# A change to a kernel

A Trainium2 kernel in raw Bass. Each change is traced through the code before it is run; then its result is given, and at the end why.

## The inputs

From the reference program:

~~~python
kernel_name = 'mk_gnn_resnorm_d2_gnn_r32_5ad580'
~~~

The reference program's inputs, by name, type and shape:

~~~text
x: float32 [3125, 64]
src: int32 [100000]
dst: int32 [100000]
edge_attr_16: float32 [100000, 16]
edge_type_4: int32 [100000]
L0_gnn_W1e: float32 [144, 64]
L0_gnn_b1e: float32 [64]
L0_gnn_W2e: float32 [64, 64]
L0_gnn_b2e: float32 [64]
L0_gnn_W1n: float32 [128, 64]
L0_gnn_b1n: float32 [64]
L0_gnn_W2n: float32 [64, 64]
L0_gnn_b2n: float32 [64]
L1_gnn_W0: float32 [4, 64, 64]
L1_gnn_root0: float32 [64, 64]
L1_gnn_b0: float32 [64]
L1_gnn_W1: float32 [4, 64, 64]
L1_gnn_root1: float32 [64, 64]
L1_gnn_b1: float32 [64]
L1_gnn_W2: float32 [4, 64, 64]
L1_gnn_root2: float32 [64, 64]
L1_gnn_b2: float32 [64]
~~~

## The kernel

This version passes the check below. Parts that the changes do not touch are left out, as marked.

~~~python
from contextlib import ExitStack
import concourse.bass as bass
from concourse import mybir
ALU = mybir.AluOpType
ACT = mybir.ActivationFunctionType
X_AXIS = mybir.AxisListType.X
F32 = mybir.dt.float32
BF16 = mybir.dt.bfloat16
I32 = mybir.dt.int32
U32 = mybir.dt.uint32
I16 = mybir.dt.int16
U16 = mybir.dt.uint16
P = 128
HID = 64
EPS = 1e-5
GT = 8
REC = HID + 4
ROW0, ROW1, PLACE, TYPE = HID, HID + 1, HID + 2, HID + 3
PER_BANK = 512 // REC
def gnn_kernel(nc, x, src, dst, edge_attr, edge_type, W1e, b1e, W2e, b2e, W1n, b1n, W2n, b2n,
               rel_w, rel_root, rel_b, out):
    N = x.shape[0]
    E, ED = edge_attr.shape
    R = rel_w[0].shape[0]
    NB = -(-N // P)
    NP = NB * P
    LAST = N - (NB - 1) * P
    EP = 125
    EC = E // EP
    EG = EC // GT
    TILES = (E + NB * (P - 1)) // P
    NG = -(-TILES // GT)
    QUADS = NG // 4
    GP = GT - 1
    LAST_TILES = TILES - (NG - 1) * GT
    BANKS = -(-NB // PER_BANK)
    CH = -(-NB // 4)
    LAYERS = 3
    assert EP * EC == E and EG % 2 == 0 and NG % 4 == 1 and GT * ED == P and R == 4
    recs = nc.dram_tensor("recs", [NG * GT * P, REC], F32, kind="Internal").ap()
    table0 = nc.dram_tensor("table0", [NP, HID], F32, kind="Internal").ap()
    table1 = nc.dram_tensor("table1", [NP * R, HID], F32, kind="Internal").ap()
    src_rows = nc.dram_tensor("src_rows", [NG, 2, P], I16, kind="Internal").ap()
    recs_by_group = recs.rearrange("(g p j) w -> p g (j w)", p=P, j=GT)
    tile_src = recs.rearrange("(g p j) w -> g p j w", p=P, j=GT)[:, :, :, ROW0:ROW0 + 1]
    def chunk(c):
        return range(4 * c, min(4 * c + 4, NB))
    with ExitStack() as ctx:
        def sb(name, shape, dt=F32):
            return ctx.enter_context(nc.sbuf_tensor(name, shape, dt))
        def ps(name, shape, dt=F32):
            return ctx.enter_context(nc.psum_tensor(name, shape, dt))
        def sem(name):
            return ctx.enter_context(nc.semaphore(name))
        ident = sb("ident", [P, P])
        ident_b = sb("ident_b", [P, P], BF16)
        ones = sb("ones", [P, P])
        before = sb("before", [P, P])
        iota_i = sb("iota_i", [P, P], I32)
# ... lines 60 to 76 left out
        b2n_c = sb("b2n_c", [HID, 1])
        w_rel = [sb(f"w_rel{l}", [HID, R + 1, HID]) for l in range(LAYERS)]
        b_rel = [sb(f"b_rel{l}", [P, HID]) for l in range(LAYERS)]
        xn = sb("xn", [P, NB, HID])
        x1 = sb("x1", [P, NB, HID])
        hn = sb("hn", [P, NB, HID])
        cat = sb("cat", [P, NP])
        dst_terms = sb("dst_terms", [P, BANKS, 512])
        terms_flat = dst_terms[:].rearrange("p a b -> p (a b)")
# ... lines 86 to 89 left out
        in_block = arena1[0:EP, 0:NB * EC // 2].bitcast(BF16).rearrange("p (k e) -> p k e", k=NB)
        y_rows = arena1[:, 0:NB * R * HID].rearrange("p (b w) -> p b w", b=NB)
        root = arena1[:, NB * R * HID:NB * (R + 1) * HID].rearrange("p (b w) -> p b w", b=NB)
        v = arena1[:, NB * (R + 1) * HID:NB * (R + 2) * HID].rearrange("p (b w) -> p b w", b=NB)
        weight = arena2[:, 0:NG * GT * R].rearrange("p (t r) -> p t r", r=R)
        def edge_row(k, dt=F32):
            return arena2[0:EP, k * EC:(k + 1) * EC].bitcast(dt)
# ... lines 97 to 137 left out
        def source_one_hot(l, s, m):
            if m == 0:
                return src_onehot[s]
            return src_onehot_early if l < LAYERS else src_onehot_late
        z = [sb(f"z{s}", [P, GT, HID]) for s in range(2)]
        src_cols = z[0][0:NG, 0:2 * P // HID, :].rearrange("g j f -> g (j f)").rearrange("g (m p) -> g m p", m=2)
# ... lines 144 to 151 left out
        sums_v = sums[:].rearrange("p (a b) -> p a b", a=BANKS)
        work = [ps(f"work{k}", [P, 512]) for k in range(4)]
        turned = work[0][:].bitcast(BF16)
        gathered_ps = [work[2 + s] for s in range(2)]
        def src_ps(l, s):
            return work[s if l > LAYERS else 1]
        def bank_blocks(c):
            return range(PER_BANK * c, min(PER_BANK * c + PER_BANK, NB))
        def bank_view(t, c, a, b):
            n = len(bank_blocks(c))
            return t[:, c, 0:n * REC].rearrange("p (i w) -> p i w", w=REC)[:, :, a:b]
# ... lines 163 to 173 left out
        dve_step = sem("dve_step")
        turn_mm = sem("turn_mm")
        turn_out = sem("turn_out")
        term_mm = sem("term_mm")
        src_terms_out = sem("src_terms_out")
        dst_terms_out = sem("dst_terms_out")
        table_stored = sem("table_stored")
        mean_ready = sem("mean_ready")
        mean_turned = sem("mean_turned")
        mean_t_out = sem("mean_t_out")
        agg_mm = sem("agg_mm")
        agg_out = sem("agg_out")
        hidden_mm = sem("hidden_mm")
        hidden_out = sem("hidden_out")
        delta_mm = sem("delta_mm")
        state_ready = sem("state_ready")
        back_mm = sem("back_mm")
        back_out = sem("back_out")
        var_ready = sem("var_ready")
        sd_ready = sem("sd_ready")
        normed = sem("normed")
        rel_mm = sem("rel_mm")
        y_out = sem("y_out")
        root_out = sem("root_out")
        layer_out = sem("layer_out")
        stored = sem("stored")
        counted = sem("counted")
        count_mm = sem("count_mm")
        off_ready = sem("off_ready")
        offsets_in = sem("offsets_in")
        ea_in = [sem(f"ea_in{s}") for s in range(2)]
        ea_turned = sem("ea_turned")
        ea_t_out = sem("ea_t_out")
        term_e_mm = sem("term_e_mm")
        rec_made = sem("rec_made")
        scatter_go = sem("scatter_go")
        rec_stored = [sem(f"rec_stored{s}") for s in range(2)]
        rec_loaded = [sem(f"rec_loaded{s}") for s in range(4)]
        rec_used = sem("rec_used")
        split_step = sem("split_step")
        split_ready = sem("split_ready")
        src_cols_in = sem("src_cols_in")
        src_rows_stored = sem("src_rows_stored")
        src_onehot_made = sem("src_onehot_made")
        src_gathered = sem("src_gathered")
# ... lines 219 to 233 left out
        def done(n, start=2):
            return n + 1 + start
        def reusable(n):
            return n + 1
        RECS = 4
        USES = [QUADS + 1, QUADS, QUADS, QUADS]
        def by_dma(l, u):
            return GP - 1 if (l < LAYERS and u == 3) or (l > LAYERS and u % 2) else GP
        def rows_of_four(l, s):
            return 16 * (by_dma(l, s) + by_dma(l, s + 2))
        def rows_of_layer(l, s):
            return rows_of_four(l, s) * QUADS + (16 * LAST_TILES if s == 0 else 0)
        def rows_landed(l, i, u, nt):
            before = sum(rows_of_layer(k, u % 2) for k in range(l)) + (16 * by_dma(l, u - 2) if u >= 2 else 0)
            return before + rows_of_four(l, u % 2) * i + 16 * min(nt, by_dma(l, u))
        def groups(eng, body):
            with eng.Fori(0, QUADS) as i:
                for u in range(4):
                    body(i, u, GP)
            body(QUADS, 0, LAST_TILES)
# ... lines 254 to 260 left out
                        body(i, u, GP)
                    ahead(i + (u + 1) // 4, (u + 1) % 4)
                    if not body_first:
                        body(i, u, GP)
            if before:
                before(QUADS, 0)
            body(QUADS, 0, LAST_TILES)
        block = ctx.enter_context(nc.Block())
        @block.sync
        def _(sp):
            for t, a in ((dst_i, dst), (src_i, src), (type_i, edge_type)):
                sp.dma_start(t, a.rearrange("(p e) -> p e", p=EP)).then_inc(edges_in, 16)
            sp.wait_ge(zeroed, 1)
            sp.dma_start(xn[:, 0:NB - 1, :],
                         x[0:(NB - 1) * P, :].rearrange("(b p) f -> p b f", p=P)).then_inc(x_in, 16)
            sp.dma_start(xn[0:LAST, NB - 1, :], x[(NB - 1) * P:N, :]).then_inc(x_in, 16)
            attr = edge_attr.rearrange("(p e) f -> p (e f)", p=EP)
            def load_attr(g, s):
                sp.wait_ge(ea_turned, g + 1)
                sp.dma_start(ea[s][:], attr[:, bass.ds(g * P, P)]).then_inc(ea_in[s], 16)
            def store_table0(l):
                sp.wait_ge(src_terms_out, CH * (l + 1))
                sp.dma_start(table0.rearrange("(b p) f -> p b f", p=P), hn[:]).then_inc(table_stored, 16)
            store_table0(0)
            sp.wait_ge(off_ready, 1)
            sp.dma_start(offsets[0:1, :], off_i[0:NG, :]).then_inc(offsets_in, 16)
            with sp.Fori(0, EG // 2) as i:
                for s in range(2):
                    load_attr(2 * i + s, s)
            for s in range(2):
                sp.wait_ge(rec_stored[s], 16 * GT * (EG // 2))
            for m in range(2):
                sp.dma_start(src_cols[:, m, :].unsqueeze(2), tile_src[:, :, GT - 1 - m, :],
                             allow_slow_non_contiguous=True).then_inc(src_cols_in, 16)
            sp.wait_ge(src_cols_cast, 1)
            sp.dma_start(src_rows, src_cols16).then_inc(src_rows_stored, 16)
            sp.wait_ge(src_rows_stored, 16)
            for l in range(2 * LAYERS):
                if 0 < l < LAYERS:
                    store_table0(l)
                if l >= LAYERS:
                    k = l - LAYERS
                    sp.wait_ge(y_out, NB * (k + 1))
                    sp.dma_start(table1.rearrange("(b p r) f -> p b (r f)", p=P, r=R),
                                 y_rows).then_inc(table_stored, 16)
                def load_group(i, u, nt, l=l):
                    g = 4 * i + u
                    sp.wait_ge(rec_used, done(l * NG + g - 4, RECS))
                    sp.dma_start(rec_in[u][:].rearrange("p j w -> p (j w)"),
                                 recs_by_group[:, bass.ds(g, 1), :].rearrange("p a w -> p (a w)")
                                 ).then_inc(rec_loaded[u], 16)
                    m = GT - by_dma(l, u)
                    sp.dma_start(src_in[u][:, 0:m, :], src_rows[bass.ds(g, 1), 0:m, :].to_broadcast([P, m, P])
                                 ).then_inc(rec_loaded[u], 16)
                groups(sp, load_group)
                if l == LAYERS:
                    sp.wait_ge(pair_zeroed, 1)
                    for k in range(1, LAYERS):
                        for m in range(2):
                            sp.dma_start(w_pair[m * HID:(m + 1) * HID, k - 1, 1 - m, :]
                                         .rearrange("i (r o) -> i r o", r=R),
                                         rel_w[k].rearrange("r i o -> i r o")).then_inc(pair_in, 16)
            sp.wait_ge(normed, 2)
            sp.dma_start(out[0:(NB - 1) * P, :].rearrange("(b p) f -> p b f", p=P),
                         hn[:, 0:NB - 1, :]).then_inc(stored, 16)
            sp.dma_start(out[(NB - 1) * P:N, :], hn[0:LAST, NB - 1, :]).then_inc(stored, 16)
            sp.wait_ge(stored, 32)
        @block.gpsimd
        def _(pool):
            pool.memset(ident[:], 0.0).then_inc(pool_step, 1)
            pool.memset(ones[:], 1.0).then_inc(pool_step, 1)
            pool.iota(iota_i[:], [[1, P]], base=0, channel_multiplier=0).then_inc(consts_made, 1)
            pool.iota(tile_i[:], [[1, GT]], base=0, channel_multiplier=GT).then_inc(consts_made, 1)
            pool.iota(node_i[:], [[P, NB]], base=0, channel_multiplier=1).then_inc(consts_made, 1)
            pool.wait_ge(pool_step, 2)
            pool.affine_select(out=ident[:], in_=ident[:], compare_op=ALU.not_equal, fill=1.0,
                               base=0, pattern=[[-1, P]], channel_multiplier=1).then_inc(consts_made, 1)
            pool.affine_select(out=before[:], in_=ones[:], compare_op=ALU.is_gt, fill=0.0,
                               base=0, pattern=[[1, P]], channel_multiplier=-1).then_inc(consts_made, 1)
            pool.wait_ge(recs_blank, 16)
            with pool.Fori(0, EG // 2) as i:
                for s in range(2):
                    pool.wait_ge(rec_made, 3 * (2 * i + s) + 9)
                    pool.sem_inc(scatter_go, 1)
                    for j in range(GT):
                        pool.indirect_dma_start(
                            recs, bass.IndirectOffsetOnAxis(ap=addr_out[s][:, j:j + 1].bitcast(U32), axis=0),
                            rec_out[s][:, j, :], None).then_inc(rec_stored[s], 16)
            for l in range(2 * LAYERS):
                pool.wait_ge(table_stored, 16 * (l + 1))
                table = table0 if l < LAYERS else table1
                field = ROW0 if l < LAYERS else ROW1
                def gather(i, u, nt, l=l):
                    n = l * NG + 4 * i + u
                    s = u % 2
                    pool.wait_ge(rec_used, done(n - 2, RECS))
                    pool.wait_ge(rec_loaded[u], 32 * (l * USES[u] + i + 1))
                    pool.sem_inc(gather_go, 1)
                    for j in range(min(nt, by_dma(l, u))):
                        pool.indirect_dma_start(
                            rows[s][:, j, :], None, table,
                            bass.IndirectOffsetOnAxis(ap=rec_in[u][:, j, field:field + 1].bitcast(U32), axis=0)
                        ).then_inc(rows_in[s], 16)
                groups(pool, gather)
        @block.scalar
        def _(act):
            act.wait_ge(zeroed, 1)
            for i in range(GT):
                act.dma_start(we8[ED * i:ED * (i + 1), i, :], W1e[2 * HID:2 * HID + ED, :]).then_inc(weights_in, 16)
            act.dma_start(w_ab[:, 0:HID], W1e[0:HID, :]).then_inc(weights_in, 16)
            act.dma_start(w_ab[:, HID:2 * HID], W1e[HID:2 * HID, :]).then_inc(weights_in, 16)
# ... lines 372 to 377 left out
            act.dma_start(b2n_c[:], b2n.rearrange("(f a) -> f a", a=1)).then_inc(weights_in, 16)
            act.dma_start(recs_by_group, no_edge[:].rearrange("p j w -> p (j w)").unsqueeze(1)
                          .to_broadcast([P, NG, GT * REC])).then_inc(recs_blank, 16)
            for l in range(LAYERS):
                act.dma_start(w_rel[l][:, 0:R, :], rel_w[l].rearrange("r i o -> i r o")).then_inc(rel_in, 16)
                act.dma_start(w_rel[l][:, R, :], rel_root[l]).then_inc(rel_in, 16)
                act.dma_start(b_rel[l][:], rel_b[l].partition_broadcast(P)).then_inc(rel_in, 16)
            def turn_state(t):
                for c in range(CH):
                    w = P * len(chunk(c))
                    act.wait_ge(turn_mm, CH * t + c + 1)
                    act.copy(cat[0:HID, 512 * c:512 * c + w], work[c % 2][0:HID, 0:w]).then_inc(turn_out, 1)
            def source_terms(l):
                for c in range(CH):
                    n = len(chunk(c))
                    act.wait_ge(term_mm, CH * l + c + 1)
                    act.copy(hn[:, 4 * c:4 * c + n, :],
                             work[c % 4][:, 0:P * n].rearrange("p (b w) -> p b w", b=n)[:, :, 0:HID]
                             ).then_inc(src_terms_out, 1)
            turn_state(0)
            source_terms(0)
            for q in (ea_t_out, onehot_out, onehot_t_out):
                act.sem_inc(q, 2)
            with act.Fori(0, EG // 2) as i:
                for s in range(2):
                    g = 2 * i + s
                    act.wait_ge(ea_turned, done(g))
                    act.wait_ge(term_e_mm, reusable(g))
                    act.copy(ea_t[s][:], work[s][:, 0:EP]).then_inc(ea_t_out, 1)
            for l in range(2 * LAYERS):
                if 0 < l < LAYERS:
                    source_terms(l)
                if l >= LAYERS:
# ... lines 411 to 416 left out
                    for b in range(NB):
                        act.wait_ge(rel_mm, NB * k + b + 1)
                        act.copy(y_rows[:, b, :], work[b % 4][:, 0:R * HID]).then_inc(y_out, 1)
                def one_hots(i, u, l=l):
                    n = l * NG + 4 * i + u
                    s = u % 2
                    if l <= LAYERS:
                        act.wait_ge(onehot_turned, done(n))
                        act.wait_ge(terms_gathered, reusable(n))
                        act.copy(onehot_t[s].rearrange("p j n -> p (j n)"), turned).then_inc(onehot_t_out, 1)
                    act.wait_ge(onehot_made, done(n))
                    act.wait_ge(summed, reusable(n))
                    act.copy(onehot[s][:], onehot_b[s][:]).then_inc(onehot_out, 1)
                def messages(i, u, nt, l=l):
                    n = l * NG + 4 * i + u
                    s = u % 2
                    if l >= LAYERS:
                        m = n - LAYERS * NG
                        act.wait_ge(src_turned, m + 1)
                        act.wait_ge(terms_gathered, reusable(n))
                        h = HID * (GT - by_dma(l, u))
                        act.copy(src_t[s][0:h, :], gathered_ps[s][0:h, HID:HID + P]).then_inc(src_t_out, 1)
                    if l < LAYERS:
                        act.wait_ge(z_ready, done(n))
                        act.activation(msg[s][:, :, 0:HID], z[s][:], ACT.Silu).then_inc(msg_ready, 1)
                staged_groups(act, one_hots, messages, body_first=l >= LAYERS)
                if l < LAYERS:
                    for c in range(CH):
                        w = P * len(chunk(c))
                        act.wait_ge(mean_turned, CH * l + c + 1)
                        act.copy(mean_t[:, 512 * c:512 * c + w], work[c % 2][0:HID + 1, 0:w]).then_inc(mean_t_out, 1)
                    for c in range(CH):
                        w = P * len(chunk(c))
                        act.wait_ge(agg_mm, CH * l + c + 1)
                        act.copy(cat[HID:P, 512 * c:512 * c + w], work[2 + c % 2][HID:P, 0:w]).then_inc(agg_out, 1)
                    for c in range(CH):
                        w = P * len(chunk(c))
                        act.wait_ge(hidden_mm, CH * l + c + 1)
                        act.activation(hidden[:, 512 * c:512 * c + w], work[c % 2][0:HID, 0:w], ACT.Silu,
                                       bias=b1n_c[:, 0:1]).then_inc(hidden_out, 1)
            act.wait_ge(var_ready, 2)
# ... lines 458 to 460 left out
        def _(pe):
# ... lines 462 to 464 left out
            def turn_state(t, nodes):
                for c in range(CH):
                    if c >= 2:
                        pe.wait_ge(turn_out, CH * t + c - 1)
                    for m, b in enumerate(chunk(c)):
                        ins = pe.transpose(work[c % 2][0:HID, m * P:(m + 1) * P], nodes[:, b, :], ident[:])
                    ins.then_inc(turn_mm, 1)
            def terms(l):
                for c in range(CH):
                    if c >= 4:
                        pe.wait_ge(src_terms_out, CH * l + c - 3)
                        pe.wait_ge(dst_terms_out, CH * l + c - 3)
                    for m, b in enumerate(chunk(c)):
                        ins = pe.matmul(work[c % 4][:, m * P:(m + 1) * P], cat[0:HID, b * P:(b + 1) * P],
                                        w_ab[:], start=True, stop=True)
                    ins.then_inc(term_mm, 1)
            turn_state(0, xn)
            pe.wait_ge(turn_out, CH)
            pe.wait_ge(counted, 1)
            pe.matmul(work[0][0:EP, 0:NB], before[0:EP, 0:EP], count[:], start=True, stop=True)
            pe.matmul(work[1][:, 0:NB], ones[0:EP, :], count[:], start=True, stop=True).then_inc(count_mm, 1)
            pe.wait_ge(dve_step, RANKED)
            pe.wait_ge(weights_in, 16 * (GT + 9))
            terms(0)
            pe.wait_ge(src_terms_out, CH)
            pe.wait_ge(dst_terms_out, CH)
            for q in (ea_turned, term_e_mm, onehot_turned, src_gathered, terms_gathered, summed):
                pe.sem_inc(q, 2)
            with pe.Fori(0, EG // 2) as i:
                for s in range(2):
                    g = 2 * i + s
                    pe.wait_ge(ea_in[s], 16 * (i + 1))
                    pe.wait_ge(ea_t_out, reusable(g))
                    pe.transpose(work[s][:, 0:EP], ea[s][:], ident[0:EP, 0:EP]).then_inc(ea_turned, 1)
                    pe.wait_ge(ea_t_out, done(g))
                    pe.wait_ge(rec_made, 3 * g + 1)
                    pe.matmul(work[2 + s][0:EP, :], ea_t[s][:], we8[:].rearrange("p i f -> p (i f)"),
                              start=True, stop=True).then_inc(term_e_mm, 1)
            pe.wait_ge(offsets_in, 16)
            pe.wait_ge(consts_cast, 1)
            pe.wait_ge(rec_made, 3 * EG + 6)
            for l in range(2 * LAYERS):
                if 0 < l < LAYERS:
                    pe.wait_ge(state_ready, CH * l)
                    terms(l)
                if l < LAYERS:
                    pe.wait_ge(src_terms_out, CH * (l + 1))
                    pe.wait_ge(dst_terms_out, CH * (l + 1))
                if l >= LAYERS:
                    k = l - LAYERS
                    if k == 0:
                        pe.wait_ge(rel_in, 16 * 3 * LAYERS)
                        pe.wait_ge(state_ready, CH * LAYERS)
                        for c in range(-(-NB // 8)):
                            if c >= 2:
                                pe.wait_ge(back_out, c - 1)
                            for m, b in enumerate(range(8 * c, min(8 * c + 8, NB))):
                                ins = pe.transpose(work[c % 2][:, m * HID:(m + 1) * HID],
                                                   cat[0:HID, b * P:(b + 1) * P], ident[0:HID, 0:HID])
                            ins.then_inc(back_mm, 1)
                        pe.wait_ge(normed, 1)
                    else:
                        pe.wait_ge(layer_out, k)
                        pe.wait_ge(pair_in, 16 * 2 * (LAYERS - 1))
                    turn_state(1 + k, x1 if k == 0 else hn)
                    pe.wait_ge(turn_out, CH * (2 + k))
                    for b in range(NB):
                        if b >= 4:
                            pe.wait_ge(y_out, NB * k + b - 3)
                            pe.wait_ge(root_out, NB * k + b - 3)
                        pe.matmul(work[b % 4][:, 0:(R + 1) * HID], cat[0:HID, b * P:(b + 1) * P],
                                  w_rel[k][:].rearrange("i r o -> i (r o)"), start=True, stop=True).then_inc(rel_mm, 1)
                    pe.wait_ge(y_out, NB * (k + 1))
                    pe.wait_ge(root_out, NB * (k + 1))
                pe.wait_ge(split_ready, l + 1)
                for a in range(BANKS):
                    pe.matmul(sums_v[:, a, :], zeros_b[:, 0:P], zeros_b[:], start=True, stop=True)
                def turn_one_hots(g, u, l=l):
                    n = l * NG + g
                    s = u % 2
                    if l > LAYERS:
                        return
                    pe.wait_ge(onehot_made, done(n))
                    pe.wait_ge(onehot_t_out, done(n - 1))
                    for j in range(GT):
                        ins = pe.transpose(turned[:, j * P:(j + 1) * P], onehot_b[s][:, j, :], ident_b[:])
                    ins.then_inc(onehot_turned, 1)
                def gather_sources(g, u, l=l):
                    n = l * NG + g
                    s = u % 2
                    pe.wait_ge(src_onehot_made, done(n))
                    pe.wait_ge(src_out, done(n - 1) if l <= LAYERS else reusable(n))
                    for m in range(GT - by_dma(l, u)):
                        source_nodes = source_one_hot(l, s, m)
                        for b in range(NB):
                            ins = pe.matmul(src_ps(l, s)[:, m * 3 * HID:(m + 1) * 3 * HID], source_nodes[:, b, :],
                                            src_split[:, b, :, :].rearrange("p k f -> p (k f)"),
                                            start=(b == 0), stop=(b == NB - 1))
                    ins.then_inc(src_gathered, 1)
                def tile_offsets(g):
                    loads[0] += 1
                    regs = [pe.alloc_register(f"off{loads[0]}_{j}") for j in range(GT)]
                    pe.load(regs, offsets[0:1, bass.ds(GT * g, GT)])
                    return regs, [pe.snap(r, min_val=0, max_val=512 * (BANKS - 1) + REC * (PER_BANK - 1))
                                  for r in regs]
                def gather_terms(g, u, l=l):
# ... lines 571 to 575 left out
                    if l <= LAYERS:
                        pe.wait_ge(onehot_t_out, done(n))
                        a, w = (0, HID) if l < LAYERS else (HID, R)
                        for j in range(GT):
                            ins = pe.matmul(gathered_ps[s][:, j * w:(j + 1) * w], onehot_t[s][:, j, :],
                                            terms_flat[:, bass.ds(off[j] + a, w)], start=True, stop=True)
                        for r in regs:
                            pe.free_register(r)
                    if l < LAYERS:
                        ins.then_inc(terms_gathered, 1)
                    else:
                        pe.wait_ge(src_out, done(n))
                        pe.transpose(gathered_ps[s][:, HID:HID + P], src_row[s][:], ident[:]).then_inc(src_turned, 1)
                def relate(g, u, l=l):
                    n = l * NG + g
                    s = u % 2
                    pe.wait_ge(src_t_out, n - LAYERS * NG + 1)
                    if by_dma(l, u) == GP:
                        pe.matmul(gathered_ps[s][:, R * HID:2 * R * HID], src_t[s][0:HID, :],
                                  w_rel[l - LAYERS][:, 0:R, :].rearrange("i r o -> i (r o)"),
                                  start=True, stop=True).then_inc(terms_gathered, 1)
                    else:
                        pe.matmul(gathered_ps[s][:], src_t[s][:],
                                  w_pair[:, l - LAYERS - 1, :, :].rearrange("i m w -> i (m w)"),
                                  start=True, stop=True).then_inc(terms_gathered, 1)
                def add_up(g, u, l=l):
                    n = l * NG + g
# ... lines 603 to 647 left out
                if l < LAYERS:
# ... lines 649 to 655 left out
                    for c in range(CH):
# ... lines 657 to 660 left out
                        pe.matmul(work[2 + c % 2][:, 0:w], w2e[:], mean_t[:, 512 * c:512 * c + w],
                                  start=True, stop=True).then_inc(agg_mm, 1)
                    for c in range(CH):
                        w = P * len(chunk(c))
# ... lines 665 to 667 left out
                        pe.matmul(work[c % 2][0:HID, 0:w], w1n[:], cat[:, 512 * c:512 * c + w],
                                  start=True, stop=True).then_inc(hidden_mm, 1)
                    for c in range(CH):
                        w = P * len(chunk(c))
# ... lines 672 to 674 left out
                        pe.matmul(work[2 + c % 2][0:HID, 0:w], w2n[:], hidden[:, 512 * c:512 * c + w],
                                  start=True, stop=True).then_inc(delta_mm, 1)
        @block.vector
        def _(dve):
            steps = [0]
            def step(ins):
                steps[0] += 1
                ins.then_inc(dve_step, 1)
                dve.wait_ge(dve_step, steps[0])
# ... lines 684 to 699 left out
            def destination_terms(l):
                for c in range(CH):
                    dve.wait_ge(src_terms_out, CH * l + c + 1)
                    for m, b in enumerate(chunk(c)):
                        at = REC * (b % PER_BANK)
                        ins = dve.tensor_copy(dst_terms[:, b // PER_BANK, at:at + HID],
                                              work[c % 4][:, m * P + HID:(m + 1) * P])
                    ins.then_inc(dst_terms_out, 1)
# ... lines 708 to 729 left out
            step(dve.tensor_tensor(passed[:], tile_f[:].unsqueeze(2).to_broadcast([P, GT, NB - 1]),
                                   tiles_end[:, 0:NB - 1].unsqueeze(1).to_broadcast([P, GT, NB - 1]), ALU.is_ge))
            step(dve.tensor_tensor(passed[:], passed[:],
                                   block_step[:].unsqueeze(1).to_broadcast([P, GT, NB - 1]), ALU.mult))
            step(dve.tensor_reduce(off_f[:], passed[:], X_AXIS, ALU.add))
            dve.tensor_copy(off_i[:], off_f[:]).then_inc(off_ready, 1)
            for k in range(NB):
                if k == NB // 2:
                    destination_terms(0)
                step(dve.tensor_tensor_scan(rank, ones_e[0:EP, :], in_block[:, k, :], first_slot[0:EP, k:k + 1],
                                            ALU.mult, ALU.add))
                step(dve.copy_predicated(slot_f, in_block[:, k, :].bitcast(U16), rank))
            step(dve.tensor_copy(slot_i, slot_f))
# ... lines 743 to 747 left out
            def make_records(g, i, s, first):
                dve.wait_ge(term_e_mm, done(g))
                if not first:
                    dve.wait_ge(rec_stored[s], 16 * GT * i)
                dve.tensor_tensor(rec_out[s][:, :, 0:HID],
                                  work[2 + s][0:EP, :].rearrange("p (j f) -> p j f", j=GT),
                                  b1e_all[0:EP, :].unsqueeze(1).to_broadcast([EP, GT, HID]),
                                  ALU.add).then_inc(rec_made, 1)
                dve.tensor_copy(rec_out[s][:, :, HID:REC].bitcast(I32),
                                meta_i[:, bass.ds(GT * g, GT), :]).then_inc(rec_made, 1)
                dve.tensor_copy(addr_out[s][:], addr[:, bass.ds(GT * g, GT)]).then_inc(rec_made, 1)
            dve.sem_inc(rec_made, 6)
            for s in range(2):
                make_records(s, 0, s, True)
            with dve.Fori(1, EG // 2) as i:
                for s in range(2):
# ... lines 764 to 769 left out
            dve.tensor_copy(src_cols16, src_cols.bitcast(I32)).then_inc(src_cols_cast, 1)
            def split(nodes):
                step(dve.tensor_copy(src_split[:, :, 0, :], nodes))
                step(dve.tensor_tensor(v, nodes, src_split[:, :, 0, :], ALU.subtract))
                step(dve.tensor_copy(src_split[:, :, 1, :], v))
                step(dve.tensor_tensor(v, v, src_split[:, :, 1, :], ALU.subtract))
                dve.tensor_copy(src_split[:, :, 2, :], v).then_inc(split_ready, 1)
            def norm(t, res):
                step(dve.tensor_reduce(stat[:, 0, :], v, X_AXIS, ALU.add))
                step(dve.tensor_scalar(stat[:, 0, :], stat[:, 0, :], 1.0 / HID, None, ALU.mult))
                step(dve.tensor_tensor(v, v, stat[:, 0, :].unsqueeze(2).to_broadcast([P, NB, HID]), ALU.subtract))
                step(dve.tensor_tensor(res[:], v, v, ALU.mult))
                dve.tensor_reduce(stat[:, 1, :], res[:], X_AXIS, ALU.add).then_inc(var_ready, 1)
                dve.wait_ge(sd_ready, t)
                step(dve.reciprocal(stat[:, 3, :], stat[:, 2, :]))
                dve.tensor_tensor(res[:], v, stat[:, 3, :].unsqueeze(2).to_broadcast([P, NB, HID]),
                                  ALU.mult).then_inc(normed, 1)
            for l in range(2 * LAYERS):
                if 0 < l < LAYERS:
                    destination_terms(l)
                if l >= LAYERS:
                    k = l - LAYERS
                    if k == 0:
                        for c in range(-(-NB // 8)):
                            n = min(8, NB - 8 * c)
                            dve.wait_ge(back_mm, c + 1)
                            dve.tensor_tensor(v[:, 8 * c:8 * c + n, :],
                                              work[c % 2][:, 0:n * HID].rearrange("p (b f) -> p b f", b=n),
                                              xn[:, 8 * c:8 * c + n, :], ALU.add).then_inc(back_out, 1)
                        dve.wait_ge(back_out, -(-NB // 8))
                        norm(1, x1)
                        dve.memset(w_pair, 0.0).then_inc(pair_zeroed, 1)
                        dve.wait_ge(rel_in, 16 * 3 * LAYERS)
                    for b in range(NB):
                        dve.wait_ge(y_out, NB * k + b + 1)
                        dve.tensor_tensor(root[:, b, :], work[b % 4][:, R * HID:(R + 1) * HID], b_rel[k][:],
                                          ALU.add).then_inc(root_out, 1)
                dve.wait_ge(src_terms_out, CH * min(l + 1, LAYERS))
                split(hn[:] if l != LAYERS else x1[:])
                def one_hots(i, u, l=l):
                    n = l * NG + 4 * i + u
                    s = u % 2
                    rec = rec_in[u]
                    dve.wait_ge(rec_loaded[u], 32 * (l * USES[u] + i + 1))
                    if l <= LAYERS:
                        dve.wait_ge(onehot_turned, reusable(n))
                    dve.wait_ge(onehot_out, reusable(n))
                    for j in range(GT):
                        ins = dve.tensor_scalar(onehot_b[s][:, j, :], iota_b[:], rec[:, j, PLACE:PLACE + 1], None,
                                                ALU.is_equal)
                    ins.then_inc(onehot_made, 1)
                    if l <= LAYERS:
                        source_one_hots(i, u)
                def source_one_hots(i, u, l=l):
                    n = l * NG + 4 * i + u
                    s = u % 2
                    dve.wait_ge(rec_loaded[u], 32 * (l * USES[u] + i + 1))
                    dve.wait_ge(src_gathered, reusable(n))
                    for m in range(GT - by_dma(l, u)):
                        ins = dve.tensor_tensor(source_one_hot(l, s, m),
                                                src_in[u][:, m:m + 1, :].to_broadcast([P, NB, P]), node_grid[:],
                                                ALU.is_equal)
                    ins.then_inc(src_onehot_made, 1)
                def source_sum(i, u, l=l):
                    m = GT - by_dma(l, u)
                    n = l * NG + 4 * i + u
                    s = u % 2
                    dve.wait_ge(src_gathered, done(n))
                    if l >= LAYERS:
                        dve.wait_ge(terms_gathered, reusable(n))
                    dve.tensor_reduce(src_row[s][:, 0:m * HID].rearrange("p (m f) -> p m f", m=m),
                                      src_ps(l, s)[:, 0:m * 3 * HID].rearrange("p (m k f) -> p m f k", m=m, k=3),
                                      X_AXIS, ALU.add).then_inc(src_out, 1)
                def messages(i, u, nt, l=l):
                    n = l * NG + 4 * i + u
                    s = u % 2
                    rec = rec_in[u]
                    types = rec[:, :, TYPE:TYPE + 1].to_broadcast([P, GT, R])
                    type_row = iota_r[:].unsqueeze(1).to_broadcast([P, GT, R])
                    dve.wait_ge(summed, reusable(n))
                    if l < LAYERS:
# ... lines 851 to 854 left out
                        nd = by_dma(l, u)
                        dve.tensor_tensor(z[s][:, 0:nd, :], rows[s][:, 0:nd, :], rec[:, 0:nd, 0:HID], ALU.add)
                        dve.wait_ge(src_out, done(n))
                        for m in range(GT - nd):
                            ins = dve.tensor_tensor(z[s][:, GT - 1 - m, :], src_row[s][:, m * HID:(m + 1) * HID],
                                                    rec[:, GT - 1 - m, 0:HID], ALU.add)
                        ins.then_inc(rec_used, 1)
                        dve.wait_ge(terms_gathered, done(n))
                        dve.wait_ge(rec_used, done(n, RECS))
                        dve.tensor_tensor(z[s][:], z[s][:], gathered_ps[s][:].rearrange("p (j f) -> p j f", j=GT),
                                          ALU.add).then_inc(z_ready, 1)
                    else:
                        k = l - LAYERS
                        m = 4 * (n - LAYERS * NG)
# ... lines 869 to 883 left out
                        dve.tensor_tensor(rows_by_type,
# ... lines 885 to 887 left out
                                          ALU.mult).then_inc(z_ready, 1)
                        dve.tensor_reduce(share[s][:], slots, X_AXIS, ALU.add).then_inc(share_step, 1)
                        dve.wait_ge(z_ready, done(n))
                        dve.tensor_reduce(msg[s][:, nd:GT, 0:HID],
                                          rows_by_type.rearrange("p (m r) f -> p m f r", r=R),
                                          X_AXIS, ALU.add).then_inc(share_step, 1)
                        dve.wait_ge(share_step, m + 3)
                        dve.wait_ge(rows_in[s], rows_landed(l, i, u, nt))
# ... lines 896 to 900 left out
                def group(i, u, nt):
                    if nt == GP:
                        one_hots(i + (u + 1) // 4, (u + 1) % 4)
                        if not (isinstance(i, int) and i == QUADS - 1 and u == 3):
                            source_one_hots(i + (u + 2) // 4, (u + 2) % 4)
                        source_sum(i + (u + 1) // 4, (u + 1) % 4)
                    messages(i, u, nt)
# ... lines 908 to 921 left out
                if l < LAYERS:
# ... lines 923 to 943 left out
                    for c in range(CH):
# ... lines 945 to 947 left out
                        dve.scalar_tensor_tensor(out=at, in0=work[2 + c % 2][0:HID, 0:w], scalar=b2n_c[:, 0:1],
                                                 in1=at, op0=ALU.add, op1=ALU.add).then_inc(state_ready, 1)
                else:
                    to = v if k == LAYERS - 1 else hn[:]
# ... lines 952 to 956 left out
                    if k < LAYERS - 1:
                        dve.tensor_scalar(hn[:], hn[:], 0.0, None, ALU.max).then_inc(layer_out, 1)
                    else:
                        step(dve.tensor_tensor(v, v, x1[:], ALU.add))
                        norm(2, hn)
RANKED = 11
_L0 = ['L0_gnn_' + n for n in ('W1e', 'b1e', 'W2e', 'b2e', 'W1n', 'b1n', 'W2n', 'b2n')]
_INS = ['x', 'src', 'dst', 'edge_attr_16', 'edge_type_4'] + _L0 + [
    f'L1_gnn_{n}{l}' for n in ('W', 'root', 'b') for l in range(3)]
def kernel(**inputs):
# ... lines 967 to 972 left out
    for name in _INS:
        a = _np.ascontiguousarray(inputs[name])
        arrays[f"in_{name}_dram"] = a
        args.append(nc.dram_tensor(f"in_{name}_dram", a.shape, _mybir.dt.from_np(a.dtype), kind="ExternalInput").ap())
    out = nc.dram_tensor("out_0_dram", args[0].shape, _mybir.dt.float32, kind="ExternalOutput").ap()
# ... lines 978 to 981 left out
~~~

## The check

Each version is built for the chip and then run in the instruction-level simulator with its race detector on. The run must end, and the outputs must be finite and agree with the reference within bounds. A version can fail by a data race, a semaphore race, a deadlock, NaN or inf, wrong values, a read of memory that it has not written, or a refusal by the build. The simulator fills memory that was never written with NaN and refuses most reads of bytes that still belong to an earlier tile. The race detector takes semaphore waits and drains, with what follows from them, as order. Queue order serves between TensorE's matmuls and transposes, except in the row-tile case below; on another engine it does not order a compute instruction's write after an earlier compute instruction's read, whatever the distance. It also counts as data races, when nothing orders them, two engines on one PSUM bank and 32-partition quadrant, reads included; two matmuls from different row tiles of one tiling mode into one bank and quadrant; and two Pool instructions in which different Q7 cores both read or both write the same 16 partitions, the cores being counted from each operand's start partition. A wait on an engine's compute instruction covers its earlier compute instructions. Most reads of SBUF or PSUM bytes last written under another tensor's name are refused, padding included.

## Change 1, to the kernel above

~~~diff
--- before.py
+++ after.py
@@ -35,6 +35,7 @@
     LAST_TILES = TILES - (NG - 1) * GT
     BANKS = -(-NB // PER_BANK)
     CH = -(-NB // 4)
+    ROOTS = -(-NB // 8)
     LAYERS = 3
     assert EP * EC == E and EG % 2 == 0 and NG % 4 == 1 and GT * ED == P and R == 4
     recs = nc.dram_tensor("recs", [NG * GT * P, REC], F32, kind="Internal").ap()
@@ -194,6 +195,7 @@
         normed = sem("normed")
         rel_mm = sem("rel_mm")
         y_out = sem("y_out")
+        root_mm = sem("root_mm")
         root_out = sem("root_out")
         layer_out = sem("layer_out")
         stored = sem("stored")
@@ -279,8 +281,11 @@
                 sp.wait_ge(ea_turned, g + 1)
                 sp.dma_start(ea[s][:], attr[:, bass.ds(g * P, P)]).then_inc(ea_in[s], 16)
             def store_table0(l):
-                sp.wait_ge(src_terms_out, CH * (l + 1))
-                sp.dma_start(table0.rearrange("(b p) f -> p b f", p=P), hn[:]).then_inc(table_stored, 16)
+                for c in range(CH):
+                    b, e = chunk(c)[0], chunk(c)[-1] + 1
+                    sp.wait_ge(src_terms_out, CH * l + c + 1)
+                    sp.dma_start(table0[b * P:e * P, :].rearrange("(b p) f -> p b f", p=P),
+                                 hn[:, b:e, :]).then_inc(table_stored, 16)
             store_table0(0)
             sp.wait_ge(off_ready, 1)
             sp.dma_start(offsets[0:1, :], off_i[0:NG, :]).then_inc(offsets_in, 16)
@@ -300,9 +305,11 @@
                     store_table0(l)
                 if l >= LAYERS:
                     k = l - LAYERS
-                    sp.wait_ge(y_out, NB * (k + 1))
-                    sp.dma_start(table1.rearrange("(b p r) f -> p b (r f)", p=P, r=R),
-                                 y_rows).then_inc(table_stored, 16)
+                    for c in range(CH):
+                        b, e = chunk(c)[0], chunk(c)[-1] + 1
+                        sp.wait_ge(y_out, NB * k + e)
+                        sp.dma_start(table1[b * P * R:e * P * R, :].rearrange("(b p r) f -> p b (r f)", p=P, r=R),
+                                     y_rows[:, b:e, :]).then_inc(table_stored, 16)
                 def load_group(i, u, nt, l=l):
                     g = 4 * i + u
                     sp.wait_ge(rec_used, done(l * NG + g - 4, RECS))
@@ -347,7 +354,7 @@
                             recs, bass.IndirectOffsetOnAxis(ap=addr_out[s][:, j:j + 1].bitcast(U32), axis=0),
                             rec_out[s][:, j, :], None).then_inc(rec_stored[s], 16)
             for l in range(2 * LAYERS):
-                pool.wait_ge(table_stored, 16 * (l + 1))
+                pool.wait_ge(table_stored, 16 * CH * (l + 1))
                 table = table0 if l < LAYERS else table1
                 field = ROW0 if l < LAYERS else ROW1
                 def gather(i, u, nt, l=l):
@@ -515,7 +522,7 @@
                     if k == 0:
                         pe.wait_ge(rel_in, 16 * 3 * LAYERS)
                         pe.wait_ge(state_ready, CH * LAYERS)
-                        for c in range(-(-NB // 8)):
+                        for c in range(ROOTS):
                             if c >= 2:
                                 pe.wait_ge(back_out, c - 1)
                             for m, b in enumerate(range(8 * c, min(8 * c + 8, NB))):
@@ -531,14 +538,20 @@
                     for b in range(NB):
                         if b >= 4:
                             pe.wait_ge(y_out, NB * k + b - 3)
-                            pe.wait_ge(root_out, NB * k + b - 3)
-                        pe.matmul(work[b % 4][:, 0:(R + 1) * HID], cat[0:HID, b * P:(b + 1) * P],
-                                  w_rel[k][:].rearrange("i r o -> i (r o)"), start=True, stop=True).then_inc(rel_mm, 1)
+                        pe.matmul(work[b % 4][:, 0:R * HID], cat[0:HID, b * P:(b + 1) * P],
+                                  w_rel[k][:, 0:R, :].rearrange("i r o -> i (r o)"),
+                                  start=True, stop=True).then_inc(rel_mm, 1)
                     pe.wait_ge(y_out, NB * (k + 1))
-                    pe.wait_ge(root_out, NB * (k + 1))
-                pe.wait_ge(split_ready, l + 1)
+                    for c in range(ROOTS):
+                        for m, b in enumerate(range(8 * c, min(8 * c + 8, NB))):
+                            ins = pe.matmul(work[c][:, m * HID:(m + 1) * HID], cat[0:HID, b * P:(b + 1) * P],
+                                            w_rel[k][:, R, :], start=True, stop=True)
+                        ins.then_inc(root_mm, 1)
                 for a in range(BANKS):
                     pe.matmul(sums_v[:, a, :], zeros_b[:, 0:P], zeros_b[:], start=True, stop=True)
+                if l >= LAYERS:
+                    pe.wait_ge(root_out, ROOTS * (k + 1))
+                pe.wait_ge(split_ready, l + 1)
                 def turn_one_hots(g, u, l=l):
                     n = l * NG + g
                     s = u % 2
@@ -790,22 +803,26 @@
                 if l >= LAYERS:
                     k = l - LAYERS
                     if k == 0:
-                        for c in range(-(-NB // 8)):
+                        for c in range(ROOTS):
                             n = min(8, NB - 8 * c)
                             dve.wait_ge(back_mm, c + 1)
                             dve.tensor_tensor(v[:, 8 * c:8 * c + n, :],
                                               work[c % 2][:, 0:n * HID].rearrange("p (b f) -> p b f", b=n),
                                               xn[:, 8 * c:8 * c + n, :], ALU.add).then_inc(back_out, 1)
-                        dve.wait_ge(back_out, -(-NB // 8))
+                        dve.wait_ge(back_out, ROOTS)
                         norm(1, x1)
                         dve.memset(w_pair, 0.0).then_inc(pair_zeroed, 1)
                         dve.wait_ge(rel_in, 16 * 3 * LAYERS)
-                    for b in range(NB):
-                        dve.wait_ge(y_out, NB * k + b + 1)
-                        dve.tensor_tensor(root[:, b, :], work[b % 4][:, R * HID:(R + 1) * HID], b_rel[k][:],
-                                          ALU.add).then_inc(root_out, 1)
                 dve.wait_ge(src_terms_out, CH * min(l + 1, LAYERS))
                 split(hn[:] if l != LAYERS else x1[:])
+                if l >= LAYERS:
+                    for c in range(ROOTS):
+                        n = min(8, NB - 8 * c)
+                        dve.wait_ge(root_mm, ROOTS * k + c + 1)
+                        dve.tensor_tensor(root[:, 8 * c:8 * c + n, :],
+                                          work[c][:, 0:n * HID].rearrange("p (b f) -> p b f", b=n),
+                                          b_rel[k][:].unsqueeze(1).to_broadcast([P, n, HID]),
+                                          ALU.add).then_inc(root_out, 1)
                 def one_hots(i, u, l=l):
                     n = l * NG + 4 * i + u
                     s = u % 2
~~~

### Trace

1. The diff, hunk by hunk.
 - `ROOTS = -(-NB // 8)` is a new constant.
 - `root_mm` is a new semaphore.
 - `store_table0` becomes CH DMAs from slices of `hn`, each adding 16 to `table_stored`.
 - The `table1` store becomes CH DMAs from slices of `y_rows`, waiting on `y_out` at `NB * k + e`.
 - Pool waits for `16 * CH * (l + 1)` on `table_stored`.
 - PE's back-transpose loop uses ROOTS.
 - PE's per-block matmul shrinks to `R * HID` = 256 columns and drops its `root_out` wait. A second loop puts root products into `work[c]` and increments `root_mm`. The zeroing matmuls on `sums_v` move ahead of the `root_out` and `split_ready` waits.
 - DVE loses the per-block root loop with its `y_out` waits. `split` now runs first, followed by a root loop per group of eight on `root_mm`.

2. Do the PSUM columns and banks fit? The root loop writes `work[c]` for c < ROOTS at columns up to 8*64 = 512 fp32, one full bank. `work` has four banks, so NB ≤ 32 is needed. `sums` has BANKS banks of up to seven blocks beside the four of `work`; with eight banks in PSUM, BANKS ≤ 4, NB ≤ 28 and ROOTS ≤ 4. The index stays legal.

3. Do the chunked stores cover the tables? For c = 0, b = 0 and e = 4, giving rows 0 to 512 of `table0` and blocks 0..3 of `hn`. The last chunk ends at e = NB and row NP. For `table1`, rows run from `b*P*R` to `e*P*R`, ending at NP*R. The wait `CH * l + c + 1` on `src_terms_out` matches ACT's one increment per chunk, and ACT increments in program order. For `table1`, `y_out` at `NB*k + e` counts exactly the blocks below e.

4. Can Pool's wait be met by the wrong increments? Several DMAs share `table_stored`, and the Trainium skill's DMA page warns that a partial count can be filled by a later DMA. The wait here is for the total of all CH stores through layer l: 16*CH at l = 0, 32*CH at l = 1, 64*CH at l = 3. Stores of layer l+1 depend on results that follow Pool's gathers of layer l, so they cannot contribute early.

5. Are PE's per-block writes still safe? Block b = 4 rewrites `work[0]` after `y_out` at NB*k+1, so ACT has read block 0. DVE no longer reads these banks during the loop, so dropping `root_out` there leaves no reader behind. Then `pe.wait_ge(y_out, NB * (k + 1))` precedes every root matmul, so ACT is out of all four banks. DVE reads `work[c]` after `root_mm` reaches ROOTS*k+c+1 while PE writes other banks. PE reuses `work` only after `root_out` at ROOTS*(k+1). This exchange is ordered.

6. Is the early zeroing of `sums_v` ordered after the last reads? For l > LAYERS, PE has waited on `layer_out` at k, which follows the previous layer's DVE work. At l = LAYERS it has waited on `normed` at 1; for 0 < l < LAYERS on `state_ready`. At l = 0 the `rec_made` wait covers earlier DVE work. Who writes `zeros_b` is left out and is not guessed at.

7. What did the removed DVE block carry? It held `dve.wait_ge(y_out, NB * k + b + 1)` ahead of `split`. What did that wait imply? At k = 0: `norm(1, x1)` increments `normed`; PE waits for `normed` at 1, turns x1 and issues matmuls; ACT copies them and increments `y_out`. Thus the old wait on DVE also said that DVE's own write of x1 had finished. For k ≥ 1 the chain was `layer_out`, PE, `rel_mm`, `y_out`, and it covered DVE's own write of `hn`.

8. What orders those writes now, at k = 0? The DVE stream is: `dve.tensor_tensor(res[:], v, ...).then_inc(normed, 1)` writing x1, `dve.memset(w_pair, 0.0)`, `dve.wait_ge(rel_in, 16 * 3 * LAYERS)`, `dve.wait_ge(src_terms_out, CH * LAYERS)`, then `step(dve.tensor_copy(src_split[:, :, 0, :], nodes))` reading x1. DVE waits on neither `normed` nor `pair_zeroed`. `rel_in` counts weight loads that ACT issued near its start. `src_terms_out` reached CH*LAYERS before the x1 write, and ACT increments it no further. Neither wait follows from the x1 write.

9. And at k = 1, l = 4? Layer 3 ends in `dve.tensor_scalar(hn[:], hn[:], 0.0, None, ALU.max).then_inc(layer_out, 1)`. The next DVE instructions are the wait on `src_terms_out` at CH*min(5, 3) = CH*3, long satisfied, and the `tensor_copy` from `hn`. DVE has no wait on `layer_out` and no drain stands between. It is an adjacent read after write of the same SBUF bytes. k = 2 repeats it.

10. Could same-engine order close it? The Trainium skill's VectorE page says the per-op DRAIN does not make a same-engine read after write safe: without a semaphore the tail of a just-written tile was read stale. The kernel itself uses `step`, or waits such as `dve.wait_ge(back_out, ROOTS)`, before such reads. The check takes waits and drains as order, so the suspicion stands.

11. Are the remaining accesses sound? The `root` rewrite waits on `root_mm`, which follows `layer_out` through PE, so the previous layer's reads of `root` are done. `b_rel` broadcast against [P, n, HID] matches; one operand is in PSUM and one in SBUF. For deadlock: DVE's `split` needs nothing from PE's new section, and PE's `root_out` wait needs only `split` and `root_mm`, so there is no cycle.

12. Weighing: stores, banks and counts hold. The fault is `split` reading x1 (l = 3) and `hn` (l = 4, 5) with DVE's own write unordered. It lies in straight-line code on every schedule, and the first to be met is x1 at l = LAYERS, with the adjacent `hn` pair next. The version should be stopped by a data race.

Verdict before the run: it fails with a data race (chance of passing: 7 in 100).

### Result

The version failed with a data race.

~~~text
RaceCondition: Single-core race (core 0)
READ(x1) without proper synchronization with prior op WRITE(x1) which is DVE instruction #4974, but this READ is only synchronized with DVE instructions through #4973.
Prior Instruction I-12359 : DVE TensorTensor wait:S[dve_step]>=97 out=[dt.float32@x1_set:[[1600, 128], [1, 1600]]] in=[dt.float32@arena1_set+8000:[[10240, 128], [1, 1600]], dt.float32@stat_set+75:[[100, 128], [1, 25], [0, 64]]] op=AluOpType.mult  update:S[normed]++1
Current Instruction I-12363 : DVE TensorCopy wait:S[src_terms_out]>=21 out=[dt.bfloat16@arena4_set:[[4800, 128], [192, 25], [1, 64]]] in=[dt.float32@x1_set:[[1600, 128], [1, 1600]]]  update:S[dve_step]++1
~~~

## Trying a fix

Step 8 found this fault: I-12363 is its `split` copy of x1, waiting only on `src_terms_out` at 21, and I-12359 is the write incrementing `normed`. Step 9's `hn` pair needs the same cure. DVE must wait on `normed`, then `layer_out`, before splitting.

~~~diff
--- before.py
+++ after.py
@@ -814,4 +814,7 @@
                         dve.memset(w_pair, 0.0).then_inc(pair_zeroed, 1)
                         dve.wait_ge(rel_in, 16 * 3 * LAYERS)
+                        dve.wait_ge(normed, 1)
+                    else:
+                        dve.wait_ge(layer_out, k)
                 dve.wait_ge(src_terms_out, CH * min(l + 1, LAYERS))
                 split(hn[:] if l != LAYERS else x1[:])
~~~

`normed` is 1 only after the x1 write, and `layer_out` is k only after the k-th `hn` write, so all three splits are ordered. Both increments precede their waits on DVE, so no deadlock arises; later increments follow the waits. The `root_mm` wait restores the link to PE before anything after `split`. The remaining risk is an arena neighbour or a wait in left-out lines that relied on the old order. Chance of passing: 88 in 100.

The patched version passed the check.

The run confirms that, in the simulator, the two added waits leave no race on x1 or `hn`; the patched version was not run on a chip. The patch cures the fault and adds no more order than the reads need. It keeps the chunked stores, `split` ahead of the root loop and the early zeroing of `sums_v`. The `layer_out` wait was not tested apart from the `normed` wait.

## Why change 1 failed

The deciding rule is the check's, and the Trainium skill's VectorE page agrees: queue order on DVE alone does not make a read after a write safe. Before the change, the `y_out` waits of the root loop ahead of `split` protected these reads, through PE and ACT.

Harm on a chip is unclear: that page gives stale tails measured between consecutive DVE ops, and says that one intervening DVE op removed them. x1 has the `w_pair` memset between, `hn` nothing.

The trace in hindsight. The forecast was right. Steps 7 and 8 decided the case, and they hold.

With NB = 25, CH = 7, ROOTS = 4 and BANKS = 4, step 2's bounds hold, though it relies on the unprinted size of `sums`. Step 6 leaves `zeros_b` open, and step 11's reads of `root` are in left-out lines; the patched version keeps both and passes the check.

The failing run stopped before it reached step 9's pair, the write and read of `hn` for k = 1 and 2. The patched version orders it with `dve.wait_ge(layer_out, k)`.

To carry over. When a loop is moved or removed on an engine, list what its waits implied by way of other engines, including that the same engine's own earlier write had finished. On VectorE, under this check, a read of a just-written buffer needs a wait that follows from that write, or a drain between them.
